# A change to a kernel

A Trainium2 kernel in raw Bass. Each change is traced through the code before it is run; then its result is given, and at the end why.

## The inputs

The reference program's inputs, by name, type and shape:

~~~text
L0_attn_x: float32 [4, 2048, 256]
L0_attn_in_proj_w: float32 [256, 768]
L0_attn_in_proj_b: float32 [768]
L0_attn_out_proj_w: float32 [256, 256]
L0_attn_out_proj_b: float32 [256]
L0_attn_freqs: float32 [2, 3]
L0_attn_mlp_w1: float32 [2, 7, 64]
L0_attn_mlp_b1: float32 [2, 64]
L0_attn_mlp_w2: float32 [2, 64, 64]
L0_attn_mlp_b2: float32 [2, 64]
L0_attn_mlp_w3: float32 [2, 64, 256]
L0_attn_mlp_b3: float32 [2, 256]
L0_attn_decay: float32 [2, 256]
L0_attn_conv_w: float32 [2, 3, 1, 256]
L0_attn_conv_b: float32 [2, 256]
L0_attn_gate_w: float32 [2, 256, 256]
L0_attn_gate_b: float32 [2, 256]
L0_ffn_fast_b: float32 [16, 16]
L0_ffn_w_fc: float32 [1024, 256]
L0_ffn_w_proj: float32 [256, 1024]
L0_ffn_u: float32 [1024, 16]
L0_ffn_v: float32 [16, 256]
L0_ffn_gate: float32 []
~~~

## The kernel

This version passes the check below. Parts that the changes do not touch are left out, as marked.

~~~python
from contextlib import ExitStack
import concourse.bass as bass
from concourse import mybir
F32 = mybir.dt.float32
F32R = mybir.dt.float32r
I32 = mybir.dt.int32
ALU = mybir.AluOpType
ACT = mybir.ActivationFunctionType
AX = mybir.AxisListType
P = 128
B, L, D = 4, 2048, 256
KT = D // P
HID, RANK = 1024, 16
HT = HID // P
ORDERS, FO, EMB = 2, 64, 3
CH = 512
TT = CH // P
CPB = L // CH
NCH = B * CPB
# ... lines 20 to 30 stand in the diff
TWO_PI = 6.283185
LEAST_NORMAL = 1.17549435e-38
def setup_stage(nc, hbm, ident, bv_row, srow, flag, V, GC1, Win, Wgate, eps, half):
    (in_w, in_b, out_b, freqs, w1, b1, w2, b2, w3, b3, decay, gate_w, fast_b, w_fc, w_proj, u, v, gate,
     filters, fc_hi, fc_lo, proj_t) = hbm
    with ExitStack() as ctx:
        def sb(name, shape, dt=F32):
            return ctx.enter_context(nc.sbuf_tensor(name, shape, dt))
        def sem(name):
            return ctx.enter_context(nc.semaphore(name))
        Vf = V[:, :, :, :].rearrange("p c n a -> p (c n a)")
        Gf = GC1[:, :, :, :].rearrange("p c n a -> p (c n a)")
        hT = Vf[:, 0:4 * L].rearrange("p (w j) -> p w j", w=4)
        fc_nat = Vf[:, 8192:10240].rearrange("p (m d) -> p m d", m=HT)
        weff = Vf[:, 8192:10240].rearrange("p (k h) -> p k h", k=KT)
        fc_tern = Vf[:, 10240:12288].rearrange("p (m d) -> p m d", m=HT)
# ... lines 47 to 65 left out
        dec = sb("dec", [P, ORDERS * KT])
        ndec = sb("ndec", [P, ORDERS * KT])
# ... lines 68 to 70 left out
        gw_f = sb("gw_f", [P, ORDERS * KT, D])
        us = sb("us", [P, HT, RANK])
# ... lines 73 to 77 left out
        fsc = sb("fsc", [P, HT])
        fth = sb("fth", [P, 2 * HT])
        psc = sb("psc", [P, KT])
        pth = sb("pth", [P, 2 * KT])
        diag = sb("diag", [P, KT, P])
# ... lines 83 to 91 stand in the diff
        ident_zero, ident_ready, iota_ready = sem("ident_zero"), sem("ident_ready"), sem("iota_ready")
        dve_step = sem("dve_step")
# ... lines 94 to 101 left out
        peak_ready, peakT_mm = sem("peak_ready"), sem("peakT_mm")
# ... lines 103 to 107 left out
        def _(sp):
            def load(dst, src, s):
                sp.dma_start(dst, src).then_inc(s, 16)
# ... lines 111 to 146 left out
        def _(pool):
            pool.memset(ident[:, :], 0.0).then_inc(ident_zero, 1)
# ... lines 149 to 151 left out
            pool.iota(jint[:, 0, :], [[-1, L]], base=L - 1, channel_multiplier=0).then_inc(iota_ready, 1)
            pool.iota(jint[:, 1, :], [[1, L]], base=0, channel_multiplier=0).then_inc(iota_ready, 1)
# ... lines 154 to 157 left out
        def _(dve):
            steps = [0]
            def link(ins):
                steps[0] += 1
                ins.then_inc(dve_step, 1)
                dve.wait_ge(dve_step, steps[0])
# ... lines 164 to 170 left out
            for o in range(ORDERS):
# ... lines 172 to 174 left out
                dve.tensor_tensor(enc[:, o, :], enc[:, o, :], rnd, ALU.subtract).then_inc(angle_ready, 1)
# ... lines 176 to 183 left out
            dve.tensor_scalar(m1[:, :], ps[0:RANK, 2, 0:D], gcol[0:RANK, :], None, ALU.mult).then_inc(rank_ready, 1)
            for nat, tern, sc, th, m, width in ((fc_nat, fc_tern, fsc, fth, HT, D), (pr_nat, pr_tern, psc, pth, KT, HID)):
# ... lines 186 to 192 left out
                for i in range(m):
                    last = dve.scalar_tensor_tensor(out=tern[:, i, :], in0=nat[:, i, :], scalar=th[:, i:i + 1],
                                                    in1=tern[:, i, :], op0=ALU.is_gt, op1=ALU.subtract)
                link(last)
            for i in range(HT):
                last = dve.tensor_scalar(fc_tern[:, i, :], fc_tern[:, i, :], fsc[:, i:i + 1], None, ALU.mult)
            last.then_inc(tern_ready, 1)
            dve.wait_ge(ident_ready, 1)
            for k in range(KT):
                last = dve.tensor_scalar(diag[:, k, :], ident[:, :], psc[:, k:k + 1], None, ALU.mult)
            last.then_inc(diag_ready, 1)
            dve.wait_ge(hi_ready, 2)
            dve.tensor_tensor(Win[1][:, :, :], win_f[:, :, :], Win[0][:, :, :].bitcast(F32), ALU.subtract)
            dve.tensor_tensor(Wgate[1][:, :, :], gw_f[:, :, :], Wgate[0][:, :, :].bitcast(F32), ALU.subtract)
            for w in range(4):
                dve.wait_ge(win_ready, w + 1)
                dve.wait_ge(l3_mm, w + 1)
                b4 = 4 * (w % 2)
# ... lines 211 to 219 stand in the diff
            dve.tensor_tensor(Vf[:, 8192:10240], Vf[:, 8192:10240],
                              ps[:, 4:8, :].rearrange("p a b -> p (a b)"), ALU.add).then_inc(weff_ready, 1)
            dve.wait_ge(weff_hi_ready, 1)
            dve.tensor_tensor(weff_lo[:, :, :], weff, weff_hi[:, :, :].bitcast(F32), ALU.subtract).then_inc(weff_lo_ready, 1)
            dve.wait_ge(projT_mm, 1)
            dve.tensor_copy(projT[:, :, :].rearrange("p m d -> p (m d)"), ps[:, 0:4, :].rearrange("p a b -> p (a b)")).then_inc(proj_ready, 1)
# ... lines 226 to 234 stand in the diff
                act.wait_ge(angle_ready, o + 1)
                act.activation(enc[:, o, :], enc[:, o, :], ACT.Sin, scale=TWO_PI).then_inc(enc_ready, 1)
            act.wait_ge(filter_in, 16 * FILTER_LOADS)
            for o in range(ORDERS):
                act.wait_ge(l1_mm, o + 1)
                act.activation(h1[:, o, :], ps[0:FO, 4 * o:4 * o + 4, :].rearrange("p a b -> p (a b)"), ACT.Gelu,
                               bias=b1s[:, o:o + 1]).then_inc(h1_ready, 1)
            for o in range(ORDERS):
                act.wait_ge(l2_mm, o + 1)
                act.activation(h2[:, o, :], ps[0:FO, 4 * o:4 * o + 4, :].rearrange("p a b -> p (a b)"), ACT.Gelu,
                               bias=b2s[:, o:o + 1]).then_inc(h2_ready, 1)
            act.wait_ge(ndec_ready, 1)
            for w in range(4):
                act.activation(hT[:, w, :], t[:, w // KT, :], ACT.Exp, scale=ndec[:, w:w + 1]).then_inc(win_ready, 1)
            act.wait_ge(weights_in, 16 * WEIGHT_LOADS)
            act.activation(Win[0][:, :, :], win_f[:, :, :], ACT.Copy).then_inc(hi_ready, 1)
            act.activation(Wgate[0][:, :, :], gw_f[:, :, :], ACT.Copy).then_inc(hi_ready, 1)
            act.wait_ge(weff_ready, 1)
            act.activation(weff_hi[:, :, :], weff, ACT.Copy).then_inc(weff_hi_ready, 1)
        @block.tensor
        def _(pe):
# ... lines 256 to 260 left out
            pe.matmul(ps[0:RANK, 2, 0:D], fbT[:, :], vs[:, :], start=True, stop=True).then_inc(m1_mm, 1)
# ... lines 262 to 286 left out
            for k in range(KT):
                for m in range(HT):
                    last = pe.transpose(ps[:, 2 * k + m // 4, (m % 4) * P:(m % 4 + 1) * P], fc_tern[:, m, k * P:(k + 1) * P], ident[:, :])
            last.then_inc(fcT_mm, 1)
            pe.wait_ge(h_ready, 4)
            for k in range(KT):
                for j in range(2):
                    last = pe.matmul(ps[:, 4 + 2 * k + j, :], m1[:, k * P:(k + 1) * P], uT[:, j * 512:j * 512 + 512],
# ... lines 295 to 297 left out
            for m in range(HT):
                for k in range(KT):
                    last = pe.transpose(ps[:, m // 2, (m % 2) * D + k * P:(m % 2) * D + (k + 1) * P],
                                        pr_tern[:, k, m * P:(m + 1) * P], ident[:, :])
            last.then_inc(projT_mm, 1)
# ... lines 303 to 309 stand in the diff
def split_mm(pe, out, w, x, start, stop, **more):
    pe.matmul(out, w[0], x[0], start=start, stop=False, **more)
    pe.matmul(out, w[1], x[0], start=False, stop=False, **more)
    return pe.matmul(out, w[0], x[1], start=False, stop=stop, **more)
def project_stage(nc, x, xnT_hbm, gc2_hbm, in_b, conv_w, conv_b, gate_b, ident, bv_row, V, GC1, Win, Wgate, eps, half):
    with ExitStack() as ctx:
        def sb(name, shape, dt=F32):
# ... lines 317 to 327 stand in the diff
        table = sb("table", [P, 1])
        taps = sb("taps", [P, 4, 6])
        kw, cb, kb, gb = taps[:, :, 0:3], taps[:, :, 3], taps[:, :, 4], taps[:, :, 5]
        pT = ctx.enter_context(nc.psum_tensor("pT", [P, KT, CH], F32))
        pn = ctx.enter_context(nc.psum_tensor("pn", [P, TT, D], F32))
# ... lines 333 to 345 stand in the diff
        tap0_done, tap1_done = sem("tap0_done"), sem("tap1_done")
        xc_ready = sem("xc_ready")
# ... lines 348 to 357 left out
        def steps(eng, step):
            step(-1, -1)
            step(0, 0)
            with eng.Fori(0, (NCH - 4) // 4) as m:
# ... lines 362 to 367 left out
        def batch(eng, s, s0):
            return s // CPB if isinstance(s, int) else batch_of[eng.engine] + s0 // CPB
        def tapped(buffer, c, k):
            at = 2 - k if c < KT else k
            return buffer[:, c, at:at + CH]
        def has(s0):
            return 0 <= s0 < NCH, s0 + 1 < NCH, s0 >= 1
        @block.sync
        def _(sp):
            sp.dma_start(cb, in_b[D:3 * D].rearrange("(c p) -> p c", p=P)).then_inc(bias_in, 16)
            for o in range(ORDERS):
                cs = slice(KT * o, KT * o + KT)
                for k in range(3):
                    sp.dma_start(kw[:, cs, k], conv_w[o, k, 0, :].rearrange("(c p) -> p c", p=P)).then_inc(bias_in, 16)
                sp.dma_start(kb[:, cs], conv_b[o, :].rearrange("(c p) -> p c", p=P)).then_inc(bias_in, 16)
# ... lines 383 to 404 stand in the diff
            def rstd(c, first=False):
                r = 6 * c
                pool.wait_ge(aggr_done, 4 * c + 4)
                if not first:
                    pool.wait_ge(xn_ready, c)
                pool.tensor_tensor(ve, mv[:, :, 1], eps[:, :], ALU.add).then_inc(rstd_step, 1)
                pool.wait_ge(rstd_step, r + 1)
                pool.tensor_tensor(rs, ve, half[:, :], ALU.pow).then_inc(rstd_step, 1)
                pool.wait_ge(rstd_step, r + 2)
                pool.tensor_tensor(nt, rs, rs, ALU.mult).then_inc(rstd_step, 1)
                pool.wait_ge(rstd_step, r + 3)
                pool.tensor_tensor(nt, nt, ve, ALU.mult).then_inc(rstd_step, 1)
                wait_alone(pool, rstd_step, r + 4, pool_passed)
                pool.tensor_scalar(nt, nt, -0.5, 1.5, ALU.mult, ALU.add).then_inc(rstd_step, 1)
                pool.wait_ge(rstd_step, r + 5)
# ... lines 420 to 432 stand in the diff
        def _(dve):
# ... lines 434 to 446 stand in the diff
                def halo(o):
                    cs = slice(KT * o, KT * o + KT)
                    near, far, inner_far, inner_near = (0, CH + 1, CH, 1) if o else (CH + 1, 0, 1, CH)
# ... lines 450 to 460 left out
                def tap(o, k_, before, done):
                    for c in range(KT * o, KT * o + KT):
                        dve.wait_ge(before, 4 * s - 4 + c + 1)
                        dve.scalar_tensor_tensor(out=xc[:, c, :], in0=tapped(ctrl[1 - par], c, k_), scalar=kw[:, c, k_:k_ + 1],
                                                 in1=xc[:, c, :], op0=ALU.mult, op1=ALU.add).then_inc(done, 1)
                def low(c):
                    dve.wait_ge(xc_hi_done, 4 * s - 4 + c + 1)
                    dve.tensor_tensor(xcs[c // KT][1][:, c % KT, :], xc[:, c, :], xcs[c // KT][0][:, c % KT, :].bitcast(F32),
                                      ALU.subtract).then_inc(xc_split_dve, 1)
# ... lines 470 to 480 stand in the diff
                    tap(0, 1, tap0_done, tap1_done)
                    tap(0, 2, tap1_done, xc_ready)
                if s0 >= 0:
# ... lines 484 to 489 left out
                if front:
                    dve.wait_ge(v_mm, s + 1)
                    dve.tensor_tensor(V[:, :, bass.ds(batch(dve, s, s0), 1), TT * k:TT * k + TT].rearrange("p c n a -> p c (n a)"),
                                      pn[:, :, :].rearrange("p i c -> p c i"),
                                      bv_row[:, :].unsqueeze(2).broadcast_to([P, D, TT]), ALU.add).then_inc(v_stored, 1)
                if back:
                    gated(0)
# ... lines 497 to 509 stand in the diff
            act.activation(table[:, :], eps[:, 0:1], ACT.Sigmoid)
            act.wait_ge(bias_in, 16 * 11)
            def step(s, s0):
                front, ahead, back = has(s0)
                par = s0 % 2
                def controls(o):
                    if s0 >= 1 and o == 0:
                        act.wait_ge(xc_ready, 4 * s)
                    for c in range(KT * o, KT * o + KT):
                        act.wait_ge(ctrl_mm, 4 * s + c + 1)
                        act.activation(ctrl[par][:, c, 1:CH + 1], pc[:, c, ::-1] if c < KT else pc[:, c, :], ACT.Identity, bias=cb[:, c:c + 1]).then_inc(ctrl_copied, 1)
# ... lines 521 to 529 left out
                def high(o):
                    act.wait_ge(gate_mm, 4 * s - 4 + KT * o + KT)
                    for c in range(KT * o, KT * o + KT):
                        act.wait_ge(xc_ready, 4 * s + c + 1)
                        act.activation(xcs[o][0][:, c % KT, :], xc[:, c, :], ACT.Copy).then_inc(xc_hi_done, 1)
# ... lines 535 to 547 left out
                    sigmoid(0)
                    sigmoid(1)
# ... lines 550 to 559 stand in the diff
                    act.wait_ge(gcT_mm, s + 1)
                    pk = (s0 - 1) % 4
                    act.activation(GC1[:, :, bass.ds(batch(act, s - 1, s0 - 1), 1), TT * pk:TT * pk + TT].rearrange("p c n a -> p c (n a)"),
                                   pn[:, :, :].rearrange("p i c -> p c i"), ACT.Copy).then_inc(gc1_stored, 1)
            steps(act, step)
        @block.tensor
        def _(pe):
            pe.sem_inc(gate_mm, 4)
            pe.sem_inc(gcT_mm, 1)
            def step(s, s0):
                front, ahead, back = has(s0)
                if front:
                    pe.wait_ge(xn_split, s + 1)
                    for c in range(4):
                        if s0 >= 1:
# ... lines 575 to 602 left out
                if back:
                    gates(0)
# ... lines 605 to 614 stand in the diff
                    pe.wait_ge(gc_done, 4 * s + KT)
                    if front:
# ... lines 617 to 619 left out
                    for i in range(TT):
                        for k in range(KT):
                            last = pe.transpose(pn[:, TT - 1 - i, k * P:(k + 1) * P], xc[:, k, i * P:(i + 1) * P], ident[:, :])
                    last.then_inc(gcT_mm, 1)
            steps(pe, step)
def mix_stage(nc, x, filters, fc_hi, fc_lo, proj_t, xnT_hbm, xf_hbm, out_b, srow, flag, V, GC1):
    with ExitStack() as ctx:
        def sb(name, shape, dt=F32):
            return ctx.enter_context(nc.sbuf_tensor(name, shape, dt))
        def sem(name):
            return ctx.enter_context(nc.semaphore(name))
# ... lines 631 to 638 stand in the diff
        r_hi = [sb(f"r_hi{i}", [P, CH], F32R) for i in range(2)]
        r_lo = [sb(f"r_lo{i}", [P, CH], F32R) for i in range(2)]
        py = [ctx.enter_context(nc.psum_tensor(f"py{i}", [P, GC, B, NA], F32)) for i in range(2)]
        pf = [ctx.enter_context(nc.psum_tensor(f"pf{i}", [P, CH], F32)) for i in range(2)]
        pp = ctx.enter_context(nc.psum_tensor("pp", [P, TT, D], F32))
        w_in, bo_in = sem("w_in"), sem("bo_in")
        sp_passed, pool_passed = sem("sp_passed"), sem("pool_passed")
        T_loaded = [sem(f"T_loaded{q}") for q in range(TILES)]
# ... lines 647 to 653 stand in the diff
        fc_mm = sem("fc_mm")
        relu_done = sem("relu_done")
        sq_done, r_hi_done = sem("sq_done"), sem("r_hi_done")
        r_split = sem("r_split")
        proj_mm = sem("proj_mm")
# ... lines 659 to 698 stand in the diff
                pool.tensor_tensor(xb[:, :, :], xb[:, :, :], bo_row[:, :].unsqueeze(1).broadcast_to([P, TT, D]), ALU.add).then_inc(xb_biased, 1)
            def save_xf(it):
                wait_alone(pool, xf_ready, it + 2, pool_passed)
                pool.dma_start(xf_hbm[bass.ds(it, 1)].rearrange("c p i d -> (c p) i d"), xb[:, :, :]).then_inc(xf_saved, 16)
# ... lines 703 to 733 stand in the diff
                        dve.wait_ge(relu_done, uu + 3)
                        dve.tensor_tensor(r[j][:, :], r[j][:, :], r[j][:, :], ALU.mult).then_inc(sq_done, 1)
                        dve.wait_ge(r_hi_done, uu + 1)
                        dve.tensor_tensor(r_lo[j][:, :], r[j][:, :], r_hi[j][:, :].bitcast(F32), ALU.subtract).then_inc(r_split, 1)
                    G = it * GPI + g
                    c0 = m * (GPI * GC) + g * GC
                    out = V[:, bass.ds(c0, GC)].rearrange("p c n a -> p (c n a)")
                    y = py[g % 2][:, :, :, :].rearrange("p c n a -> p (c n a)")
                    dve.wait_ge(tile_mm, G * TILES + 2 * TILES)
                    if order == 0:
# ... lines 744 to 762 stand in the diff
                    act.wait_ge(r_split, uu + 1)
                    act.activation(r[j][:, :], pf[j][:, :], ACT.Relu).then_inc(relu_done, 1)
                    act.wait_ge(sq_done, uu + 1)
                    act.wait_ge(proj_mm, uu + 1)
                    act.activation(r_hi[j][:, :], r[j][:, :], ACT.Copy).then_inc(r_hi_done, 1)
        @block.tensor
        def _(pe):
            pe.sem_inc(fc_mm, HT)
            pe.sem_inc(proj_mm, 2)
# ... lines 772 to 785 stand in the diff
                if m == 0:
                    pe.wait_ge(xf_ready, it + 1)
                for i in range(TT):
                    for n, part in enumerate((r_hi, r_lo)):
                        last = pe.matmul(pp[:, i, :], part[m % 2][:, i * P:(i + 1) * P], wproj[:, m, :],
                                         start=(m == 0 and n == 0 and i % 2 == 0), stop=(m == HT - 1 and n == 1),
# ... lines 792 to 826 stand in the diff
                    proj(it, HT - 1)
                groups(pe, order, body)
def output_stage(nc, out, out_w, gc2_hbm, xf_hbm, ident, V):
    with ExitStack() as ctx:
        def sb(name, shape, dt=F32):
            return ctx.enter_context(nc.sbuf_tensor(name, shape, dt))
        def sem(name):
            return ctx.enter_context(nc.semaphore(name))
        wo = sb("wo", [P, KT, D])
        ys = [sb(f"ys{i}", [P, TT, D]) for i in range(2)]
        gc2 = [sb(f"gc2_{i}", [P, KT, CH]) for i in range(2)]
        yg = [sb(f"yg{i}", [P, KT, CH]) for i in range(2)]
        xf = [sb(f"xf{i}", [P, TT, D]) for i in range(2)]
        pT = [ctx.enter_context(nc.psum_tensor(f"pyT{i}", [P, KT, CH], F32)) for i in range(2)]
        po = [ctx.enter_context(nc.psum_tensor(f"po{i}", [P, TT, D], F32)) for i in range(2)]
        wo_in = sem("wo_in")
        sp_passed, pool_passed = sem("sp_passed"), sem("pool_passed")
# ... lines 844 to 854 left out
        def _(sp):
            sp.dma_start(wo[:, :, :], out_w.rearrange("(k p) c -> p k c", p=P)).then_inc(wo_in, 16)
            def load(m, first):
                for i in range(2):
                    c = m * 2 + i
                    if not first:
                        wait_alone(sp, yg_ready, c + 1, sp_passed)
                    sp.dma_start(gc2[i][:, :, :], gc2_hbm[bass.ds(c, 1)].rearrange("c p k t -> (c p) k t")).then_inc(gc2_loaded[i], 16)
                    if not first:
                        wait_alone(sp, out_saved[i], m * 16, sp_passed)
                    sp.dma_start(xf[i][:, :, :], xf_hbm[bass.ds(c, 1)].rearrange("c p i d -> (c p) i d")).then_inc(xf_loaded[i], 16)
# ... lines 866 to 869 left out
        def _(pool):
            with pool.Fori(0, NCH // 2) as m:
                for i in range(2):
                    c = m * 2 + i
                    wait_alone(pool, out_ready, c + 3, pool_passed)
                    pool.dma_start(out_tiles[bass.ds(c, 1)].rearrange("c p i d -> (c p) i d"), xf[i][:, :, :]).then_inc(out_saved[i], 16)
            for i in range(2):
                pool.wait_ge(out_saved[i], 8 * NCH)
        @block.scalar
        def _(act):
            act.sem_inc(yT_mm, 2)
            with act.Fori(0, B) as n:
                for k in range(CPB):
                    c = n * CPB + k
                    act.wait_ge(yT_mm, c + 1)
                    act.activation(ys[k % 2][:, :, :].rearrange("p i c -> p c i"),
                                   V[:, :, bass.ds(n, 1), TT * k:TT * k + TT].rearrange("p c n a -> p c (n a)"),
                                   ACT.Copy).then_inc(ys_ready, 1)
        @block.vector
        def _(dve):
            dve.sem_inc(yg_ready, 2)
            dve.sem_inc(out_ready, 2)
            dve.sem_inc(out_mm, 2)
            with dve.Fori(0, NCH // 2) as m:
                for i in range(2):
# ... lines 895 to 898 left out
                    dve.tensor_tensor(yg[i][:, :, :], pT[i][:, :, :], gc2[i][:, :, :], ALU.mult).then_inc(yg_ready, 1)
# ... lines 900 to 903 left out
        def _(pe):
            pe.wait_ge(wo_in, 16)
            with pe.Fori(0, NCH // 2) as m:
                for i in range(2):
# ... lines 908 to 910 left out
                    for k in range(KT):
                        for t in range(TT):
                            last = pe.transpose(pT[i][:, k, t * P:(t + 1) * P], ys[i][:, t, k * P:(k + 1) * P], ident[:, :])
# ... lines 914 to 916 left out
                    for t in range(TT):
# ... lines 918 to 920 left out
def conv_ffn_kernel(nc, x, in_w, in_b, out_w, out_b, freqs, w1, b1, w2, b2, w3, b3, decay, conv_w, conv_b,
                    gate_w, gate_b, fast_b, w_fc, w_proj, u, v, gate, out):
    filters = nc.dram_tensor("filters", [ORDERS * D, PADDED], F32).ap()
# ... lines 924 to 930 stand in the diff
        def sb(name, shape, dt=F32):
# ... lines 932 to 938 stand in the diff
        with ExitStack() as weights:
            Win = [weights.enter_context(nc.sbuf_tensor(f"win_{part}", [P, KT, 3 * D], F32R)) for part in ("hi", "lo")]
            Wgate = [weights.enter_context(nc.sbuf_tensor(f"wgate_{part}", [P, ORDERS * KT, D], F32R)) for part in ("hi", "lo")]
            hbm = (in_w, in_b, out_b, freqs, w1, b1, w2, b2, w3, b3, decay, gate_w, fast_b, w_fc, w_proj, u, v, gate,
                   filters, fc_hi, fc_lo, proj_t)
            setup_stage(nc, hbm, ident, bv_row, srow, flag, V, GC1, Win, Wgate, eps, half)
            project_stage(nc, x, xnT_hbm, gc2_hbm, in_b, conv_w, conv_b, gate_b, ident, bv_row, V, GC1, Win, Wgate, eps, half)
        mix_stage(nc, x, filters, fc_hi, fc_lo, proj_t, xnT_hbm, xf_hbm, out_b, srow, flag, V, GC1)
        output_stage(nc, out, out_w, gc2_hbm, xf_hbm, ident, V)
# ... lines 948 to 966 left out
~~~

## The check

Each version is built for the chip and then run in the instruction-level simulator with its race detector on. The run must end, and the outputs must be finite and agree with the reference within bounds. A version can fail by a data race, a semaphore race, a deadlock, NaN or inf, wrong values, a read of memory that it has not written, or a refusal by the build. The simulator fills memory that was never written with NaN and refuses most reads of bytes that still belong to an earlier tile.

## Change 1, to the kernel above

~~~diff
--- before.py
+++ after.py
@@ -20,11 +20,14 @@
 NA = L // P
 COLS = B * NA
 PADDED = P - 1 + L
-NEAR = 4
-TAIL_FROM = (NEAR - 1) * P + 1
+NEAR = 3
+MID_FROM = (NEAR - 1) * P + 1
+FAR_FROM = NEAR * P + 1
+FARS = (NA - NEAR - 1) // NEAR
 GC = 8
 TC = 2
 TILES = GC // TC
+GROUPS = ORDERS * D // GC
 GPI = D // GC // (NCH // ORDERS)
 ITERS = NCH // ORDERS
 ROUND = 12582912.0
@@ -83,9 +86,8 @@
         weff_hi = sb("weff_hi", [P, KT, HID], F32R)
         weff_lo = sb("weff_lo", [P, KT, HID], F32R)
         projT = sb("projT", [P, HT, D], F32R)
-        mx4 = sb("mx4", [P, 4])
-        mx1 = sb("mx1", [P, 1])
-        mxr = sb("mxr", [1, 2])
+        peaks = sb("peaks", [P, 2, 4])
+        reach = sb("reach", [1, 1 + GROUPS])
         ps = ctx.enter_context(nc.psum_tensor("ps_setup", [P, 8, 512], F32))
         filter_in, weights_in = sem("filter_in"), sem("weights_in")
         FILTER_LOADS, WEIGHT_LOADS = 22, 8
@@ -211,9 +213,10 @@
                 dve.scalar_tensor_tensor(out=hT[:, w, :], in0=ps[:, b4:b4 + 4, :].rearrange("p a b -> p (a b)"),
                                          scalar=b3s[:, w:w + 1], in1=hT[:, w, :], op0=ALU.add, op1=ALU.mult).then_inc(h_ready, 1)
             dve.wait_ge(h_ready, 4)
-            dve.tensor_reduce(mx4[:, 0:KT], hT[:, 0:KT, 0:L - TAIL_FROM], AX.X, ALU.max, apply_absolute_value=True)
-            link(dve.tensor_reduce(mx4[:, KT:2 * KT], hT[:, KT:2 * KT, TAIL_FROM:L], AX.X, ALU.max, apply_absolute_value=True))
-            dve.tensor_reduce(mx1[:, :], mx4[:, :], AX.X, ALU.max).then_inc(peak_ready, 1)
+            for i, first in enumerate((MID_FROM, FAR_FROM)):
+                dve.tensor_reduce(peaks[:, i, 0:KT], hT[:, 0:KT, 0:L - first], AX.X, ALU.max, apply_absolute_value=True)
+                last = dve.tensor_reduce(peaks[:, i, KT:2 * KT], hT[:, KT:2 * KT, first:L], AX.X, ALU.max, apply_absolute_value=True)
+            last.then_inc(peak_ready, 1)
             dve.wait_ge(fcT_mm, 1)
             link(dve.tensor_copy(Vf[:, 8192:10240], ps[:, 0:4, :].rearrange("p a b -> p (a b)")))
             dve.wait_ge(lr_mm, 1)
@@ -226,9 +229,10 @@
             dve.wait_ge(srow_mm, 1)
             dve.tensor_copy(srow[:, :], ps[:, 4, 0:D])
             dve.wait_ge(peakT_mm, 1)
-            link(dve.tensor_reduce(mxr[:, 0:1], ps[0:1, 5, 0:P], AX.X, ALU.max))
-            link(dve.tensor_scalar(mxr[:, 1:2], mxr[:, 0:1], LEAST_NORMAL, None, ALU.is_ge))
-            link(dve.tensor_copy(flag[:, :], mxr[:, 1:2]))
+            link(dve.tensor_reduce(reach[:, 0:1], ps[0:1, 6, :], AX.X, ALU.max))
+            link(dve.tensor_reduce(reach[:, 1:1 + GROUPS], ps[0:1, 5, :].rearrange("p (g c) -> p g c", c=GC), AX.X, ALU.max))
+            link(dve.tensor_scalar(reach[:, :], reach[:, :], LEAST_NORMAL, None, ALU.is_ge))
+            link(dve.tensor_copy(flag[:, :], reach[:, :]))
         @block.scalar
         def _(act):
             for o in range(ORDERS):
@@ -303,7 +307,10 @@
             pe.wait_ge(diag_ready, 1)
             pe.matmul(ps[:, 4, 0:D], ones[:, :], diag[:, :, :].rearrange("p k c -> p (k c)"), start=True, stop=True).then_inc(srow_mm, 1)
             pe.wait_ge(peak_ready, 1)
-            pe.transpose(ps[0:1, 5, 0:P], mx1[:, :], ident[:, :]).then_inc(peakT_mm, 1)
+            for i in range(2):
+                for w in range(4):
+                    last = pe.transpose(ps[0:1, 5 + i, w * P:(w + 1) * P], peaks[:, i, w:w + 1], ident[:, :])
+            last.then_inc(peakT_mm, 1)
 def wait_alone(eng, sem, value, passed):
     eng.wait_ge(sem, value)
     eng.sem_inc(passed, 1)
@@ -317,11 +324,10 @@
             return ctx.enter_context(nc.sbuf_tensor(name, shape, dt))
         def sem(name):
             return ctx.enter_context(nc.semaphore(name))
-        xt = sb("xt", [P, TT, D])
+        xt = [sb(f"xt{i}", [P, TT, D]) for i in range(2)]
         norms = sb("norms", [P, TT, 11])
         stats, mv, ve, rs, nt = norms[:, :, 0:6], norms[:, :, 6:8], norms[:, :, 8], norms[:, :, 9], norms[:, :, 10]
         xn = [sb("xn_hi", [P, KT, CH], F32R), sb("xn_lo", [P, KT, CH], F32R)]
-        xnF = sb("xnF", [P, KT, CH])
         ctrl = [sb(f"ctrl{i}", [P, 4, CH + 2]) for i in range(2)]
         xc = sb("xc", [P, 4, CH])
         xcs = [[sb(f"xc_{part}{o}", [P, KT, CH], F32R) for part in ("hi", "lo")] for o in range(ORDERS)]
@@ -333,13 +339,13 @@
         pc = ctx.enter_context(nc.psum_tensor("pc", [P, 4, CH], F32))
         bias_in = sem("bias_in")
         sp_passed, pool_passed, dve_passed = sem("sp_passed"), sem("pool_passed"), sem("dve_passed")
-        x_loaded = sem("x_loaded")
+        x_loaded = [sem(f"x_loaded{i}") for i in range(2)]
         stat_done, aggr_done = sem("stat_done"), sem("aggr_done")
         rstd_step = sem("rstd_step")
         xn_ready = sem("xn_ready")
         xT_mm = sem("xT_mm")
-        xn_hi_done, xnF_copied, xn_split = sem("xn_hi_done"), sem("xnF_copied"), sem("xn_split")
-        xnF_saved = sem("xnF_saved")
+        xn_hi_done, xn_split = sem("xn_hi_done"), sem("xn_split")
+        xn_saved = [sem("xn_hi_saved"), sem("xn_lo_saved")]
         ctrl_mm, ctrl_copied = sem("ctrl_mm"), sem("ctrl_copied")
         v_mm, v_stored = sem("v_mm"), sem("v_stored")
         halo_done = sem("halo_done")
@@ -383,22 +389,26 @@
                 sp.dma_start(gb[:, cs], gate_b[o, :].rearrange("(c p) -> p c", p=P)).then_inc(bias_in, 16)
             sp.sem_inc(gc2_saved, 16)
             x_tiles = x.rearrange("n (q i p) d -> (n q) p i d", i=TT, p=P)
-            def load_x(c):
-                sp.dma_start(xt[:, :, :], x_tiles[bass.ds(c, 1)].rearrange("c p i d -> (c p) i d")).then_inc(x_loaded, 16)
-            load_x(0)
+            def load_x(c, c0):
+                sp.dma_start(xt[c0 % 2][:, :, :], x_tiles[bass.ds(c, 1)].rearrange("c p i d -> (c p) i d")).then_inc(x_loaded[c0 % 2], 16)
+            load_x(0, 0)
+            load_x(1, 1)
             def step(s, s0):
                 front, ahead, back = has(s0)
+                if 0 <= s0 and s0 + 2 < NCH:
+                    wait_alone(sp, xT_mm, s + 1, sp_passed)
+                    load_x(s + 2, s0 + 2)
                 if ahead:
-                    wait_alone(sp, xnF_copied, s + 2, sp_passed)
-                    sp.dma_start(xnT_hbm[bass.ds(s + 1, 1)].rearrange("c p k t -> (c p) k t"), xnF[:, :, :]).then_inc(xnF_saved, 16)
-                if s0 + 2 < NCH:
-                    wait_alone(sp, xT_mm, s + 2, sp_passed)
-                    load_x(s + 2)
+                    for part, done in ((0, xn_hi_done), (1, xn_split)):
+                        wait_alone(sp, done, s + 2, sp_passed)
+                        sp.dma_start(xnT_hbm[part, bass.ds(s + 1, 1)].rearrange("c p k t -> (c p) k t"),
+                                     xn[part][:, :, :].bitcast(F32)).then_inc(xn_saved[part], 16)
                 if back:
                     wait_alone(sp, gc_done, 4 * s + 4, sp_passed)
                     sp.dma_start(gc2_hbm[bass.ds(s - 1, 1)].rearrange("c p k t -> (c p) k t"), xc[:, KT:2 * KT, :]).then_inc(gc2_saved, 16)
             steps(sp, step)
-            sp.wait_ge(xnF_saved, 16 * NCH)
+            for part in range(2):
+                sp.wait_ge(xn_saved[part], 16 * NCH)
             sp.wait_ge(gc2_saved, 16 * NCH + 16)
         @block.gpsimd
         def _(pool):
@@ -420,13 +430,13 @@
                 pool.tensor_tensor(rs, rs, nt, ALU.mult).then_inc(rstd_step, 1)
             def step(s, s0):
                 front, ahead, back = has(s0)
+                if s0 + 2 < NCH:
+                    rstd(s + 2)
                 if back:
                     for c in (1, 3):
                         pool.wait_ge(xc_hi_done, 4 * s - 4 + c + 1)
                         pool.tensor_tensor(xcs[c // KT][1][:, c % KT, :], xc[:, c, :], xcs[c // KT][0][:, c % KT, :].bitcast(F32),
                                            ALU.subtract).then_inc(xc_split_pool, 1)
-                if s0 + 2 < NCH:
-                    rstd(s + 2)
             rstd(0, True)
             steps(pool, step)
         @block.vector
@@ -434,13 +444,19 @@
             dve.sem_inc(gc1_stored, 1)
             dve.sem_inc(gc_done, 4)
             dve.sem_inc(xc_ready, 4)
-            def statistics(c):
-                dve.wait_ge(x_loaded, 16 * c + 16)
+            def statistics(c, c0):
+                dve.wait_ge(x_loaded[c0 % 2], (c - c0 % 2) * 8 + 16)
                 for i in range(TT):
-                    dve.bn_stats(stats[:, i, :], xt[:, i, :]).then_inc(stat_done, 1)
+                    dve.bn_stats(stats[:, i, :], xt[c0 % 2][:, i, :]).then_inc(stat_done, 1)
                 for i in range(TT):
                     wait_alone(dve, stat_done, 4 * c + i + 1, dve_passed)
                     dve.bn_aggr(mv[:, i, :], stats[:, i, :]).then_inc(aggr_done, 1)
+            def normalise(c, c0):
+                dve.wait_ge(rstd_step, 6 * c + 6)
+                buf = xt[c0 % 2]
+                for i in range(TT):
+                    last = dve.tensor_scalar(buf[:, i, :], buf[:, i, :], mv[:, i, 0:1], rs[:, i:i + 1], ALU.subtract, ALU.mult)
+                last.then_inc(xn_ready, 1)
             def step(s, s0):
                 front, ahead, back = has(s0)
                 par, k = s0 % 2, s0 % 4
@@ -470,11 +486,8 @@
                 def gated(c):
                     dve.wait_ge(gate_done, 4 * s - 4 + c + 1)
                     dve.tensor_tensor(xc[:, c, :], pc[:, c, :], xc[:, c, :], ALU.mult).then_inc(gc_done, 1)
-                if ahead:
-                    dve.wait_ge(rstd_step, 6 * s + 12)
-                    for i in range(TT):
-                        last = dve.tensor_scalar(xt[:, i, :], xt[:, i, :], mv[:, i, 0:1], rs[:, i:i + 1], ALU.subtract, ALU.mult)
-                    last.then_inc(xn_ready, 1)
+                if s0 + 2 < NCH:
+                    statistics(s + 2, s0 + 2)
                 if s0 >= 0:
                     halo(0)
                 if back:
@@ -497,13 +510,16 @@
                     gated(1)
                 if ahead:
                     dve.wait_ge(xn_hi_done, s + 2)
-                    dve.tensor_tensor(xn[1][:, :, :], xnF[:, :, :], xn[0][:, :, :].bitcast(F32), ALU.subtract).then_inc(xn_split, 1)
-                if s0 + 2 < NCH:
-                    statistics(s + 2)
+                    if s0 >= 0:
+                        dve.wait_ge(xn_saved[1], 16 * s + 16)
+                    dve.tensor_tensor(xn[1][:, :, :], pT[:, :, :], xn[0][:, :, :].bitcast(F32), ALU.subtract).then_inc(xn_split, 1)
                 if back:
                     gated(2)
                     gated(3)
-            statistics(0)
+                if s0 + 2 < NCH:
+                    normalise(s + 2, s0 + 2)
+            statistics(0, 0)
+            normalise(0, 0)
             steps(dve, step)
         @block.scalar
         def _(act):
@@ -550,10 +566,8 @@
                 if ahead:
                     act.wait_ge(xT_mm, s + 2)
                     if s0 >= 0:
-                        act.wait_ge(xnF_saved, 16 * s + 16)
-                    act.activation(xnF[:, :, :], pT[:, :, :], ACT.Copy).then_inc(xnF_copied, 1)
-                    act.wait_ge(xnF_copied, s + 2)
-                    act.activation(xn[0][:, :, :], xnF[:, :, :], ACT.Copy).then_inc(xn_hi_done, 1)
+                        act.wait_ge(xn_saved[0], 16 * s + 16)
+                    act.activation(xn[0][:, :, :], pT[:, :, :], ACT.Copy).then_inc(xn_hi_done, 1)
                 if back:
                     sigmoid(2)
                     sigmoid(3)
@@ -605,10 +619,10 @@
                 if ahead:
                     pe.wait_ge(xn_ready, s + 2)
                     if s0 >= 0:
-                        pe.wait_ge(xnF_copied, s + 1)
+                        pe.wait_ge(xn_split, s + 1)
                     for k in range(KT):
                         for i in range(TT):
-                            last = pe.transpose(pT[:, k, i * P:(i + 1) * P], xt[:, i, k * P:(k + 1) * P], ident[:, :])
+                            last = pe.transpose(pT[:, k, i * P:(i + 1) * P], xt[(s0 + 1) % 2][:, i, k * P:(k + 1) * P], ident[:, :])
                     last.then_inc(xT_mm, 1)
                 if back:
                     gates(1)
@@ -631,8 +645,8 @@
         wfc = [sb("wfc_hi", [P, KT, HID], F32R), sb("wfc_lo", [P, KT, HID], F32R)]
         wproj = sb("wproj", [P, HT, D], F32R)
         T = sb("T", [P, TILES, TC, NEAR * P])
-        xraw = sb("xraw", [P, KT, CH])
-        xn = [sb("xm_hi", [P, KT, CH], F32R), sb("xm_lo", [P, KT, CH], F32R)]
+        Tmid = sb("Tmid", [P, GC, P])
+        xn = [[sb(f"xm_{part}{i}", [P, KT, CH], F32R) for part in ("hi", "lo")] for i in range(2)]
         xb = sb("xb", [P, TT, D])
         bo_row = sb("bo_row", [P, D])
         r = [sb(f"r{i}", [P, CH]) for i in range(2)]
@@ -647,7 +661,8 @@
         tile_mm = sem("tile_mm")
         far_loaded, far_used = sem("far_loaded"), sem("far_used")
         y_out = sem("y_out")
-        xraw_loaded, xn_hi_done, xn_split = sem("xraw_loaded"), sem("xn_hi_done"), sem("xn_split")
+        mid_loaded = sem("mid_loaded")
+        xn_loaded = [sem(f"xn_loaded{i}") for i in range(2)]
         xb_loaded, xb_biased = sem("xb_loaded"), sem("xb_biased")
         scaled, xf_saved = sem("scaled"), sem("xf_saved")
         xf_ready = sem("xf_ready")
@@ -659,40 +674,53 @@
         ctx.enter_context(nc.allow_non_contiguous_dma(reason="a few small vectors, one value a partition"))
         block = ctx.enter_context(nc.Block())
         hankel = bass.AP(filters.tensor, 0, [[1, P], [PADDED, ORDERS * D], [1, L]])
-        FAR = (NA // NEAR - 1) * TILES
+        FAR = FARS * TILES
         def groups(eng, order, body):
-            with eng.Fori(0, ITERS) as m:
-                body(m, m + ITERS * order)
+            with eng.Fori(0, ITERS // 2) as half_m:
+                for i in range(2):
+                    body(half_m * 2 + i, half_m * 2 + (i + ITERS * order), i)
+        def lags(order, A0, count):
+            return P * (NA - A0 - count) if order == 0 else P * A0
         @block.sync
         def _(sp):
             for dst, src in ((wfc[0], fc_hi), (wfc[1], fc_lo), (wproj, proj_t)):
                 sp.dma_start(dst[:, :, :].bitcast(F32), src).then_inc(w_in, 16)
             sp.sem_inc(tile_mm, TILES)
+            sp.sem_inc(mid_loaded, 16)
             tail = sp.value_load(flag[0:1, 0:1], min_val=0, max_val=1)
             for order in range(ORDERS):
-                def body(m, it):
+                def body(m, it, i):
                     for g in range(GPI):
                         G = it * GPI + g
                         row = m * (GPI * GC) + (order * D + g * GC)
-                        def load(slot, q, block_, s):
-                            first = L - NEAR * P * (block_ + 1) if order == 0 else NEAR * P * block_
+                        def load(slot, q, A0, s):
+                            first = lags(order, A0, NEAR)
                             sp.dma_start(T[:, slot, :, :], hankel[:, bass.ds(row + q * TC, TC), first:first + NEAR * P]).then_inc(s, 16)
                         wait_alone(sp, tile_mm, G * TILES + 1, sp_passed)
                         load(0, 0, 0, T_loaded[0])
                         wait_alone(sp, tile_mm, G * TILES + 2, sp_passed)
+                        middle = sp.value_load(flag[0:1, bass.ds(G + 1, 1)], min_val=0, max_val=1)
+                        with sp.If(middle > 0):
+                            first = lags(order, NEAR, 1)
+                            sp.dma_start(Tmid[:, :, :], hankel[:, bass.ds(row, GC), first:first + P]).then_inc(mid_loaded, 16)
+                        with sp.Else():
+                            wait_alone(sp, mid_loaded, G * 16 + 16, sp_passed)
+                            sp.sem_inc(mid_loaded, 16)
                         with sp.If(tail > 0):
                             for j in range(FAR):
-                                load(1, j % TILES, 1 + j // TILES, far_loaded)
+                                load(1, j % TILES, NEAR + 1 + NEAR * (j // TILES), far_loaded)
                                 wait_alone(sp, far_used, G * FAR + (j + 1), sp_passed)
                         for q in range(1, TILES):
-                            wait_alone(sp, tile_mm, G * TILES + q + 1, sp_passed)
+                            if q > 1:
+                                wait_alone(sp, tile_mm, G * TILES + q + 1, sp_passed)
                             load(q, q, 0, T_loaded[q])
                 groups(sp, order, body)
         @block.gpsimd
         def _(pool):
             x_tiles = x.rearrange("n (q i p) d -> (n q) p i d", i=TT, p=P)
-            def load_raw(c):
-                pool.dma_start(xraw[:, :, :], xnT_hbm[bass.ds(c, 1)].rearrange("c p k t -> (c p) k t")).then_inc(xraw_loaded, 16)
+            def load_xn(c, i):
+                for part in range(2):
+                    pool.dma_start(xn[i][part][:, :, :].bitcast(F32), xnT_hbm[part, bass.ds(c, 1)].rearrange("c p k t -> (c p) k t")).then_inc(xn_loaded[i], 16)
             def load_xb(it):
                 pool.dma_start(xb[:, :, :], x_tiles[bass.ds(it, 1)].rearrange("c p i d -> (c p) i d")).then_inc(xb_loaded, 16)
                 wait_alone(pool, xb_loaded, it * 16 + 16, pool_passed)
@@ -703,31 +731,30 @@
                 wait_alone(pool, xf_saved, it * 16 + 16, pool_passed)
             pool.dma_start(bo_row[:, :], bass.AP(out_b.tensor, 0, [[0, P], [1, D]])).then_inc(bo_in, 16)
             pool.wait_ge(bo_in, 16)
-            load_raw(0)
+            load_xn(0, 0)
+            load_xn(1, 1)
             load_xb(0)
-            with pool.Fori(1, NCH) as i:
-                wait_alone(pool, xn_split, i, pool_passed)
-                load_raw(i)
-                save_xf(i - 1)
-                load_xb(i)
+            with pool.Fori(0, NCH // 2 - 1) as pair:
+                for i in range(2):
+                    c = pair * 2 + (1 + i)
+                    wait_alone(pool, fc_mm, c * HT + HT, pool_passed)
+                    load_xn(c + 1, i)
+                    save_xf(c - 1)
+                    load_xb(c)
+            save_xf(NCH - 2)
+            load_xb(NCH - 1)
             save_xf(NCH - 1)
         @block.vector
         def _(dve):
             dve.sem_inc(y_out, 2)
             dve.sem_inc(r_split, 2)
-            def split_x(it):
-                dve.wait_ge(xn_hi_done, it + 1)
-                dve.tensor_tensor(xn[1][:, :, :], xraw[:, :, :], xn[0][:, :, :].bitcast(F32), ALU.subtract).then_inc(xn_split, 1)
             def finish(it):
                 dve.wait_ge(proj_mm, it * HT + HT + 2)
                 dve.tensor_tensor(pp[:, :, :], pp[:, :, :], srow[:, :].unsqueeze(1).broadcast_to([P, TT, D]), ALU.mult).then_inc(scaled, 1)
                 dve.wait_ge(scaled, it + 1)
                 dve.wait_ge(xb_biased, it + 1)
                 dve.tensor_tensor(xb[:, :, :], pp[:, :, :], xb[:, :, :], ALU.add).then_inc(xf_ready, 1)
-            def body(m, it, order, prev):
-                split_x(it)
-                if prev is not None:
-                    finish(prev)
+            def body(m, it, order):
                 for g in range(GPI):
                     for j in range(2):
                         uu = it * HT + (2 * g + j)
@@ -744,19 +771,13 @@
                         dve.tensor_tensor(out, y, GC1[:, bass.ds(c0, GC)].rearrange("p c n a -> p (c n a)"), ALU.mult).then_inc(y_out, 1)
                     else:
                         dve.tensor_copy(out, y).then_inc(y_out, 1)
-            body(0, 0, 0, None)
-            with dve.Fori(1, ITERS) as m:
-                body(m, m, 0, m - 1)
-            with dve.Fori(0, ITERS) as m:
-                body(m, m + ITERS, 1, m + (ITERS - 1))
-            finish(NCH - 1)
+                finish(it)
+            for order in range(ORDERS):
+                groups(dve, order, lambda m, it, i: body(m, it, order))
         @block.scalar
         def _(act):
             act.sem_inc(relu_done, 2)
             with act.Fori(0, NCH) as it:
-                act.wait_ge(xraw_loaded, it * 16 + 16)
-                act.wait_ge(fc_mm, it * HT + HT)
-                act.activation(xn[0][:, :, :], xraw[:, :, :], ACT.Copy).then_inc(xn_hi_done, 1)
                 for m in range(HT):
                     uu, j = it * HT + m, m % 2
                     act.wait_ge(fc_mm, uu + HT + 1)
@@ -772,14 +793,14 @@
             pe.sem_inc(xf_ready, 1)
             tail = pe.value_load(flag[0:1, 0:1], min_val=0, max_val=1)
             pe.wait_ge(w_in, 16 * 3)
-            def fc(it, m):
+            def fc(it, m, i):
                 if m == 0:
-                    pe.wait_ge(xn_split, it + 1)
+                    pe.wait_ge(xn_loaded[i], (it - i) * 16 + 32)
                 pe.wait_ge(relu_done, it * HT + (m + 1))
                 ws = slice(m * P, (m + 1) * P)
                 for k in range(KT):
                     last = split_mm(pe, pf[m % 2][:, :], (wfc[0][:, k, ws], wfc[1][:, k, ws]),
-                                    (xn[0][:, k, :], xn[1][:, k, :]), k == 0, k == KT - 1)
+                                    (xn[i][0][:, k, :], xn[i][1][:, k, :]), k == 0, k == KT - 1)
                 last.then_inc(fc_mm, 1)
             def proj(it, m):
                 pe.wait_ge(r_split, it * HT + (m + 3))
@@ -792,35 +813,41 @@
                                          skip_group_check=True)
                 last.then_inc(proj_mm, 1)
             for order in range(ORDERS):
-                def body(m, it):
+                def body(m, it, i):
                     for g in range(GPI):
                         G = it * GPI + g
                         y = py[g % 2]
-                        def conv(slot, q, block_):
-                            for c in range(TC):
-                                for A in range(NEAR * block_, NEAR * block_ + NEAR):
-                                    j = A - NEAR * block_
-                                    if order == 0:
-                                        j = NEAR - 1 - j
-                                    last = pe.matmul(y[:, q * TC + c, :, A:NA], T[:, slot, c, j * P:(j + 1) * P],
-                                                     V[:, bass.ds(m * (GPI * GC) + (g * GC + q * TC + c), 1), :, 0:NA - A]
-                                                     .rearrange("p c n a -> p (c n) a"),
-                                                     start=(q == 0 and c == 0 and A == 0), stop=True, skip_group_check=True)
+                        def conv(tile, c, A0, count):
+                            for A in range(A0, A0 + count):
+                                j = A - A0 if order else A0 + count - 1 - A
+                                last = pe.matmul(y[:, c, :, A:NA], tile[:, j * P:(j + 1) * P],
+                                                 V[:, bass.ds(m * (GPI * GC) + (g * GC + c), 1), :, 0:NA - A]
+                                                 .rearrange("p c n a -> p (c n) a"),
+                                                 start=(c == 0 and A == 0), stop=True, skip_group_check=True)
                             return last
                         def near(q):
                             pe.wait_ge(T_loaded[q], G * 16 + 16)
-                            conv(q, q, 0).then_inc(tile_mm, 1)
+                            for c in range(TC):
+                                last = conv(T[:, q, c, :], q * TC + c, 0, NEAR)
+                            last.then_inc(tile_mm, 1)
                         pe.wait_ge(y_out, G + 1)
                         near(0)
+                        middle = pe.value_load(flag[0:1, bass.ds(G + 1, 1)], min_val=0, max_val=1)
+                        with pe.If(middle > 0):
+                            pe.wait_ge(mid_loaded, G * 16 + 32)
+                            for c in range(GC):
+                                conv(Tmid[:, c, :], c, NEAR, 1)
                         with pe.If(tail > 0):
                             for j in range(FAR):
                                 pe.wait_ge(far_loaded, G * (16 * FAR) + 16 * (j + 1))
-                                conv(1, j % TILES, 1 + j // TILES).then_inc(far_used, 1)
-                        fc(it, 2 * g)
+                                for c in range(TC):
+                                    last = conv(T[:, 1, c, :], (j % TILES) * TC + c, NEAR + 1 + NEAR * (j // TILES), NEAR)
+                                last.then_inc(far_used, 1)
+                        fc(it, 2 * g, i)
                         near(1)
                         if g > 0:
                             proj(it, 2 * g - 1)
-                        fc(it, 2 * g + 1)
+                        fc(it, 2 * g + 1, i)
                         near(2)
                         near(3)
                         proj(it, 2 * g)
@@ -924,7 +951,7 @@
     fc_hi = nc.dram_tensor("fc_hi", [P, KT, HID], F32).ap()
     fc_lo = nc.dram_tensor("fc_lo", [P, KT, HID], F32).ap()
     proj_t = nc.dram_tensor("proj_t", [P, HT, D], F32).ap()
-    xnT_hbm = nc.dram_tensor("xnT_hbm", [NCH, P, KT, CH], F32).ap()
+    xnT_hbm = nc.dram_tensor("xnT_hbm", [2, NCH, P, KT, CH], F32).ap()
     gc2_hbm = nc.dram_tensor("gc2_hbm", [NCH, P, KT, CH], F32).ap()
     xf_hbm = nc.dram_tensor("xf_hbm", [NCH, P, TT, D], F32).ap()
     with ExitStack() as ctx:
@@ -932,7 +959,7 @@
             return ctx.enter_context(nc.sbuf_tensor(name, shape, dt))
         ident = sb("ident", [P, P])
         bv_row, srow = sb("bv_row", [P, D]), sb("srow", [P, D])
-        flag = sb("flag", [1, 1], I32)
+        flag = sb("flag", [1, 1 + GROUPS], I32)
         eps, half = sb("eps", [P, TT]), sb("half", [P, TT])
         V = sb("V", [P, D, B, NA])
         GC1 = sb("GC1", [P, D, B, NA])
~~~

### Trace

1. Hunks in order.
   - Constants: NEAR 4→3, MID_FROM=257, FAR_FROM=385, FARS=(16-3-1)//3=4, GROUPS=64.
   - Setup: `peaks` and `reach` replace `mx4`, `mx1`, `mxr`. Eight transposes go into `ps` banks 5 and 6. `flag` grows to [1,65].
   - Project: two `xt` buffers with `x_loaded[2]`. `xnF` is gone, so ACT and DVE read `pT` directly. `xn` hi and lo are saved under `xn_saved[2]`. Statistics, rstd and normalise move one chunk ahead.
   - Mix: `T` shrinks; `Tmid`, `mid_loaded` and double-buffered `xn` loaded from HBM appear. `finish` moves to the end of its iteration, and all engines but ACT and Pool use `groups`.
   - Kernel: `xnT_hbm` gains a leading 2.

2. Lag cover. Block A touches lags 128A-127 to 128A+127. Block 3 starts at 257 = MID_FROM and block 4 at 385 = FAR_FROM. Far blocks start at 4, 7, 10, 13, three each, ending at 15. For order 0 the old base of block A was P*(15-A); `lags(0,3,1)` gives P*12 for A=3, which agrees, and `lags(0,13,3)` gives 0. Order 0 is stored reversed, so `0:L - first` holds exactly the lags from `first` up. Cover is complete.

3. Flag indices. Bank 5 column w*128+p is channel w*128+p, and `(g c)` with c=8 gives group = channel/8. In order 1, row = 32m+256+8g, so row/8 = 32+4m+g, which equals G = (m+8)*4+g. The last G is 63, read at `flag` column 64 of 65. Tail comes from bank 6 (`FAR_FROM`, i=1). The indices agree.

4. Is bank 6 free for the new transposes? The DVE instruction forming weff reads `ps[:, 4:8, :]` whole, and the passing PE code already wrote banks 4 and 5 after it; whichever unseen wait protects those protects bank 6 of the same instruction. DVE's copy of bank 4 lies in a different bank from 5 and 6. Each transpose has the form of the old `mx1` one, [P,1] to [1,P]. Repeated starts in a bank clear bits, not data, as the Trainium skill's PSUM page says. The DVE reads wait `peakT_mm`, on the last transpose, and matmuls complete in order. The reach chain is linked throughout. Closed.

5. `xt` rotation. Chunk c uses `xt[c%2]`. Waits `(c - c0 % 2) * 8 + 16`: c=0 gives 16, 1 gives 16, 2 gives 32, 15 gives 128, matching eight loads per buffer. SP reloads for s+2 after `xT_mm` s+1, meaning chunk s was transposed. Two loads on one semaphore cannot be in flight together, since chunk s was transposed after it landed. At step 13 chunk 15 loads; step 14 loads none.

6. Could statistics of chunk c overwrite `mv` while Pool or normalise still needs chunk c-1? Normalise(c-1) waits `rstd_step` 6(c-1)+6, after Pool's read of `mv`; statistics(c) follows on DVE with a `stat_done` wait before each `bn_aggr`. Pool's rstd(c) waits `xn_ready` c, so `rs` is not overwritten early. rstd(0, True) needs `aggr_done` 4, which precedes normalise(0). No overlap.

7. `pT` and `xn`. PE at step s waits `xn_split` s+1: DVE has split chunk s, itself after `xn_hi_done`, so ACT has finished too. ACT and DVE never read `pT` at once, which matters because the skill's PSUM page makes even two reads of one bank collide. ACT's write of `xn[0]` waits `xn_saved[0]` 16s+16 (chunks 0..s), DVE's of `xn[1]` likewise. PE's front matmuls on the old chunk are covered as before by `xT_mm` s+2. DVE has one PSUM input.

8. Deadlock in project? At a middle step s=5, SP needs `xT_mm` 6, from PE step 4. DVE starts with chunk 7, loaded there. Pool's rstd(7) now precedes its splits and needs `aggr_done` 32 (this step's first DVE work) and `xn_ready` 7 (step 4). ACT waits `xT_mm` 7, for which PE needs `xn_ready` 7 and `xn_split` 6, both of step 4. SP then takes `xn_hi_done` 7, `xn_split` 7, `gc_done` 24 = 4+4*5. No cycle on the visible lines.

9. `mid_loaded`. It starts at 16. Group G adds 16 by DMA or by `sem_inc`; PE waits 16G+32, all of them. Could G's DMA overwrite `Tmid` in use? SP has waited `tile_mm` 4G+2, near(1) of G-1, which PE issues after G-1's middle matmuls. Could G-1's DMA still be counting? PE waited for it before near(1). In the Else branch SP waits 16G+16 first. At G=0 that is the initial 16. PE and SP read the same flag cell, so branches agree.

10. PSUM groups. `py` is 8*4*16*4 = 2048 bytes, one bank. The start flag stands only at c=0, A=0. Middle matmuls for c=2..7 come before their A=0 matmuls: columns 3..15 are overwritten with bits clear, then A=0 accumulates there and overwrites 0..2. The written bits give the right sum. All of it precedes near(3), whose `tile_mm` DVE awaits.

11. Slot 1: near(1) of G-1 is awaited as `tile_mm` 4G+2, and far loads each await `far_used`, so dropping the repeated wait at q=1 is covered.

12. Mix `xn`. Chunk it waits `(it - i) * 16 + 32`: 32, 32, 64, 64, and 256 at it=15. Both parts together make 32, so no partial count passes. Pool at c waits `fc_mm` 8c+8; less the initial 8, iterations 0..c-1 are done, freeing buffer i of chunk c-1. c runs 1..14, loading through 15, then save 14, load 15, save 15.

13. `finish(it)` waits `proj_mm` 8it+10; PE issues proj(it,7) without needing anything of it+1. `xb_biased` it+1 follows save of it-1. PE's next proj waits `xf_ready` it+1. No cycle.

14. Space. Mix: 205824 + 2852 (outer tensors) = 208676 bytes, below about 208 KiB. Project: 209236 + 2852 = 212088, and about 212192 with 32-byte rounding; `xt` replaces `xnF`, so only `flag` adds 256. Tight, but below 208 KiB. Setup cannot be totalled; its growth is about half a KiB.

15. Forecast. No fault follows from the printed lines. The riskiest new access is the `Tmid` DMA, closed by `wait_alone(sp, tile_mm, G * TILES + 2, sp_passed)`. Remaining doubt lies in the builder's view of the If/Else and the narrow space. A pass is expected.

Verdict before the run: it passes the check (chance of passing: 80 in 100).

### Result

The version passed the check.

## Why change 1 passed

A near version failed with a semaphore race:

~~~text
SemaphoreRace: DVE (I-833) waits for semaphore $140 x_loaded >= 16, which can be met by SP (I-409) (incremented it to 16) and also by SP (I-410) (incremented it to 32): on hardware the wait may pass after either.
~~~

From that version to this one:

~~~diff
--- before.py
+++ after.py
@@ -340,5 +340,5 @@
         bias_in = sem("bias_in")
         sp_passed, pool_passed, dve_passed = sem("sp_passed"), sem("pool_passed"), sem("dve_passed")
-        x_loaded = sem("x_loaded")
+        x_loaded = [sem(f"x_loaded{i}") for i in range(2)]
         stat_done, aggr_done = sem("stat_done"), sem("aggr_done")
         rstd_step = sem("rstd_step")
@@ -391,5 +391,5 @@
             x_tiles = x.rearrange("n (q i p) d -> (n q) p i d", i=TT, p=P)
             def load_x(c, c0):
-                sp.dma_start(xt[c0 % 2][:, :, :], x_tiles[bass.ds(c, 1)].rearrange("c p i d -> (c p) i d")).then_inc(x_loaded, 16)
+                sp.dma_start(xt[c0 % 2][:, :, :], x_tiles[bass.ds(c, 1)].rearrange("c p i d -> (c p) i d")).then_inc(x_loaded[c0 % 2], 16)
             load_x(0, 0)
             load_x(1, 1)
@@ -446,5 +446,5 @@
             dve.sem_inc(xc_ready, 4)
             def statistics(c, c0):
-                dve.wait_ge(x_loaded, 16 * c + 16)
+                dve.wait_ge(x_loaded[c0 % 2], (c - c0 % 2) * 8 + 16)
                 for i in range(TT):
                     dve.bn_stats(stats[:, i, :], xt[c0 % 2][:, i, :]).then_inc(stat_done, 1)
~~~

The place where it could most easily have broken is the loading of `xt`. `load_x(0, 0)` and `load_x(1, 1)` go out back to back, with nothing waited on between them, into two buffers. `x_loaded = [sem(f"x_loaded{i}") for i in range(2)]` gives each buffer its own count. `statistics` waits `(c - c0 % 2) * 8 + 16`: 16 for chunks 0 and 1, 32 for chunk 2, 128 for chunk 15, the full count of its buffer's loads so far. The next load of a buffer waits `xT_mm`, so its previous chunk has landed and been transposed, and one load at a time counts on each semaphore.

The near version put both loads on one `x_loaded` and waited `16 * c + 16`. The message says that DVE's wait for 16 could be met by SP's I-409 and also by I-410, likely the two opening loads; I-833 is likely the wait of `statistics(0, 0)`. The rule comes from the message, and the Trainium skill's DMA page agrees: a DMA's completion is up to 16 separate increments, so two DMAs sharing a semaphore can reach 16 before either has landed. The kernel before the change had one `xt`, reloaded only after `xT_mm`, so its single semaphore served one load at a time.

On a chip. No chip run of this version is shown, and a pass in the simulator leaves that open.

The trace in hindsight. The forecast was right. Step 5 decided it, counting each buffer's semaphore and showing that its loads cannot overlap. Step 1 is false in "Statistics, rstd and normalise move one chunk ahead": only normalise goes from chunk s+1 to s+2, while `statistics(s + 2)` and `rstd(s + 2)` keep their chunk and only come earlier in the step. Step 6 uses the right order all the same. Step 13 is one short in "PE's next proj waits `xf_ready` it+1": the projection after `finish(it)` is that of it+1, and by `pe.wait_ge(xf_ready, it + 1)` it waits for it+2, the initial 1 plus finishes 0 to it. There is still no cycle. The space sums 208676, 212088 and 212192 recount. Step 4 rested on an unseen wait for bank 6, step 8 on visible lines, and step 14 left setup untotalled. The pass settles these for the check, with the If/Else doubt. The last step named `Tmid` as riskiest; its closing line holds, but the near run broke at `x_loaded`.

To carry over. When a change double-buffers a DMA load so that two loads are in flight, check that each buffer has its own completion semaphore and that each wait equals the full count of that buffer's loads so far, or that each wait on a shared semaphore counts every load that is ordered neither after the wait nor after the loads it counts.
